# A change to a kernel

A Trainium2 kernel in raw Bass for eight cores. Each change is traced through the code before it is run; then its result is given, and at the end why.

## The inputs

The reference program's inputs, by name, type and shape, before any split over the cores:

~~~text
L0_attn_hidden_states: float32 [4, 2048, 2048]
L0_attn_w_q: float32 [128, 2048]
L0_attn_w_k: float32 [128, 2048]
L0_attn_w_v: float32 [128, 2048]
L0_attn_w_o: float32 [2048, 128]
L0_attn_gate: float32 [1]
L0_attn_M: float32 [128, 128]
L0_attn_z: float32 [128]
L0_ffn_w_gate: float32 [8192, 2048]
L0_ffn_w_up: float32 [8192, 2048]
L0_ffn_w_down: float32 [2048, 8192]
~~~

## The kernel

This version passes the check below. Parts that the changes do not touch are left out, as marked.

~~~python
import numpy as np
import concourse.bass as bass
import concourse.mybir as mybir
from concourse.bass_utils import run_bass_kernel_spmd
from contextlib import ExitStack
F32 = mybir.dt.float32
BF16 = mybir.dt.bfloat16
F16 = mybir.dt.float16
F8 = mybir.dt.float8e4
U16 = mybir.dt.uint16
Alu = mybir.AluOpType
Act = mybir.ActivationFunctionType
Axis = mybir.AxisListType
B, S, H, D, I = 4, 2048, 2048, 128, 8192
T = 1024
HT = T // 2
NC = H // 128
NG = I // 2048
EPS_ATT = 1e-6
EPS_LN = 1e-5
W_UNIT = 2.0 ** -14
A_UNIT = 2.0 ** -6
W_MAX = 6.0 * W_UNIT
A_MAX = 7.5 * A_UNIT
ROUND_512 = 1.5 * 2.0 ** 32
STICKY = 2.0 ** 110
TINY = 2.0 ** -100
SILU_SCALE = 2.0 ** 16
Y_SCALE = 2.0 ** 32
EXP_BITS = 0x7F80
ALL_BITS = 0x7FFF
KV_ORDER = (0, 1, 4, 5, 2, 3, 6, 7)
def units():
    order = [("gu", 0, t) for t in range(NC)]
    for g in range(NG):
        if g + 1 < NG:
            order += [("gu", g + 1, t) for t in range(NC)]
        order += [("dn", g, j) for j in range(NC // 2)]
    return order
UNITS = units()
NU = len(UNITS)
def gu_index(v):
    if 0 <= v < NU and UNITS[v][0] == "gu":
        return UNITS[v][1] * NC + UNITS[v][2]
    return None
def dn_index(v):
    if 0 <= v < NU and UNITS[v][0] == "dn":
        return (UNITS[v][1] * (NC // 2) + UNITS[v][2]) * 4
    return None
def gu_unit(n):
    return [v for v in range(NU) if gu_index(v) == n][0]
def dn_unit(e):
    return [v for v in range(NU) if dn_index(v) == e - e % 4][0]
LAST = (NG - 1) * NC * 2
DN_ALL = NG * NC * 2
def part_buffer(e):
    return e % 2 if e % (2 * NC) < 4 else e % 4
def part_uses(e, b):
    return sum(1 for k in range(e) if part_buffer(k) == b)
def slots_to_quantize(u):
    if not 0 <= u < NU:
        return []
    kind, g, t = UNITS[u]
    if kind == "gu" and g > 0:
        return [(g - 1) * NC + t]
    if kind == "dn" and g == NG - 2:
        return [(NG - 1) * NC + 2 * t, (NG - 1) * NC + 2 * t + 1]
    return []
def build_program():
    nc = bass.Bass("TRN2", target_bir_lowering=False)
    xown = nc.dram_tensor("xown", [NC, 128, T], F32, kind="ExternalInput").ap()
    xprev = nc.dram_tensor("xprev", [NC, 128, T], F32, kind="ExternalInput").ap()
    wqA = nc.dram_tensor("wqA", [128, H], F32, kind="ExternalInput").ap()
    wkA = nc.dram_tensor("wkA", [128, H], F32, kind="ExternalInput").ap()
    wvA = nc.dram_tensor("wvA", [128, H], F32, kind="ExternalInput").ap()
    woA = nc.dram_tensor("woA", [128, H], F32, kind="ExternalInput").ap()
    Mm = nc.dram_tensor("Mm", [D, D], F32, kind="ExternalInput").ap()
    zv = nc.dram_tensor("zv", [D, 1], F32, kind="ExternalInput").ap()
    gate = nc.dram_tensor("gate", [128, 1], F32, kind="ExternalInput").ap()
    cflag = nc.dram_tensor("cflag", [128, 1], F32, kind="ExternalInput").ap()
    umask = nc.dram_tensor("umask", [128, 128], F32, kind="ExternalInput").ap()
    identf = nc.dram_tensor("identf", [128, 128], F32, kind="ExternalInput").ap()
    swapf = nc.dram_tensor("swapf", [128, 128], F32, kind="ExternalInput").ap()
    onesh = nc.dram_tensor("onesh", [128, 128], F32, kind="ExternalInput").ap()
    wgA = nc.dram_tensor("wgA", [NG, NC, 128, H], F32, kind="ExternalInput").ap()
    wuA = nc.dram_tensor("wuA", [NG, NC, 128, H], F32, kind="ExternalInput").ap()
    wdA = nc.dram_tensor("wdA", [NG, NC, 128, H], F32, kind="ExternalInput").ap()
    yout = nc.dram_tensor("y", [8, 128, H], F32, kind="ExternalOutput").ap()
    resd = nc.dram_tensor("resd", [NC // 2, 128, 8, 2, 128], F32, kind="Internal").ap()
    with ExitStack() as st:
        sem = lambda n: st.enter_context(nc.semaphore(n))
        sb = lambda n, shp, dt=F32: st.enter_context(nc.sbuf_tensor(n, shp, dt))
        XQ = sb("XQ", [128, NC * T], BF16)
        INTER = sb("INTER", [128, NC * T])
        IQ = sb("IQ", [128, NC * T], BF16)
        WST = [sb("WST0", [128, 4096]), sb("WST1", [128, 4096])]
        ABS = sb("ABS", [128, 4096], BF16)
        Y16 = sb("Y16", [128, 4096], F16)
        WQ = [sb("WQ0", [128, 4096], BF16), sb("WQ1", [128, 4096], BF16)]
        YB = sb("YB", [128, 2 * HT])
        IM = sb("IM", [128, 4 * T], BF16)
        IABS, IRUN, IEM, IINV = (IM[:, i * T:(i + 1) * T] for i in range(4))
        Q8 = sb("Q8", [128, T], F8)
        AM = [sb("AM0", [128, 256], BF16), sb("AM1", [128, 256], BF16)]
        AMX = sb("AMX", [128, 256], BF16)
        WEM = sb("WEM", [128, 256], BF16)
        WINV = sb("WINV", [128, 256], BF16)
        swapb = sb("swapb", [128, 128], BF16)
        bank = [st.enter_context(nc.psum_tensor(f"bank{i}", [128, 512], F32)) for i in range(8)]
        psP, psI = bank[6], bank[7]
        kvbank = lambda k: bank[k % 4][:, (k // 4) * 256:(k // 4 + 1) * 256]
        rbank = (bank[3], bank[4], bank[5], bank[7])
        turn_bank = lambda n: (bank[0], bank[3], bank[4], bank[5])[n % 4] if n < NC else psI
        islot = lambda t: INTER[:, t * T:(t + 1) * T]
        ihalf = lambda t, hf: INTER[:, t * T + hf * HT:t * T + (hf + 1) * HT]
        ps = lambda p: bank[p % 6]
# ... lines 117 to 121 left out
        lobf = lambda ap: ap.bitcast(BF16).rearrange("p (n two) -> p n two", two=2)[:, :, 0]
        wtile = lambda v, i: WST[v % 2][:, i * 2048:(i + 1) * 2048]
        pair3 = lambda ap: ap.rearrange("p (i c m) -> p i c m", i=2, m=128)
        part = [YB[:, 0:HT], YB[:, HT:2 * HT], IABS[:].bitcast(F32), IRUN[:].bitcast(F32)]
        ypart = lambda e: part[part_buffer(e)]
        words = lambda a, n: IQ[:, 2 * a:2 * (a + n)].bitcast(F32)
        halfs = lambda a, n: IQ[:, 2 * a:2 * a + n]
        mwords = lambda a, n: IM[:, 2 * a:2 * (a + n)].bitcast(F32)
# ... lines 130 to 159 left out
        yt = INTER[:].rearrange("p (j k m) -> p j k m", k=8, m=256)
# ... lines 161 to 164 left out
        avg = [YB[:, 644 + 16 * b:648 + 16 * b] for b in range(4)]
        fvar = [YB[:, 648 + 16 * b:650 + 16 * b] for b in range(4)]
        fstd = [YB[:, 650 + 16 * b:652 + 16 * b] for b in range(4)]
        off = YB[:, 704:712]
        yres = [words(2048 * k, 2048) for k in range(4)] + [WST[k // 2][:, (k % 2) * 2048:(k % 2 + 1) * 2048] for k in range(4)]
        d_const = sem("d_const")
        d_turn = [sem(f"d_turn{i}") for i in range(6)]
        d_wat = [sem(f"d_wat{i}") for i in range(4)]
        d_x = [sem(f"d_x{c}") for c in range(NC)]
        d_w = [[sem(f"d_w{s}{i}") for i in range(2)] for s in range(2)]
        d_acc = [sem(f"d_acc{i}") for i in range(4)]
        d_rl = [sem(f"d_rl{j}") for j in range(NC // 2)]
        d_out = sem("d_out")
        wat_cast, w_sum, w_mean, cst_bf, neg_set, zero_set, gate_sig, gate_two = (
# ... lines 179 to 201 left out
        iq_y, iq_c, iq_o = sem("iq_y"), sem("iq_c"), sem("iq_o")
        dn_mm, dn_cp, dn_add = sem("dn_mm"), sem("dn_cp"), sem("dn_add")
        t_mm, t_cp = sem("t_mm"), sem("t_cp")
        y_sq, y_tot, y_avg, y_msq, y_var, y_rec, y_std, y_off, y_nrm_s, y_nrm_v = (
            sem("y_sq"), sem("y_tot"), sem("y_avg"), sem("y_msq"), sem("y_var"), sem("y_rec"), sem("y_std"),
            sem("y_off"), sem("y_nrm_s"), sem("y_nrm_v"))
        def multiplied(h, v):
            if gu_index(v) is not None:
                h.wait_ge(gu_mm, 2 * gu_index(v) + 2)
            else:
                h.wait_ge(dn_mm, dn_index(v) + 4)
        def down_read(h, n):
            h.wait_ge(dn_cp, min(n, LAST))
            if n > LAST:
                h.wait_ge(dn_add, 2 * (n - LAST))
        def bank_read(h, p):
            if p >= 0:
                if gu_index(p // 4) is not None:
                    h.wait_ge(i_mul, 2 * gu_index(p // 4) + (p % 4) // 2 + 1)
                else:
                    down_read(h, dn_index(p // 4) + p % 4 + 1)
        with nc.Block() as blk:
            @blk.sync
            def _(h):
                def load(v, i):
                    kind, g, t = UNITS[v]
                    if kind == "gu":
                        src = (wgA, wuA)[i][g, t]
                    else:
                        src = wdA[g, 2 * t + i]
                    if v >= 2:
                        h.wait_ge(w_y, 2 * (v - 2) + i + 1)
                    h.dma_start(out=wtile(v, i), in_=src).then_inc(d_w[v % 2][i], 16)
                def load_xp(c):
                    if c >= 8:
                        h.wait_ge(wat_cast, (c - 8) // 2 + 1)
                    h.dma_start(out=islot(c), in_=xprev[c]).then_inc(d_x[c], 16)
# ... lines 239 to 269 left out
                for n in range(2 * NC):
                    h.wait_ge(t_cp, n + 1)
                    c, hf = n % NC, n // NC
                    h.dma_start(out=resd[c // 2][:, 4 * hf:4 * hf + 4, c % 2, :],
                                in_=turned[n % 6].rearrange("p (k m) -> p k m", m=128)).then_inc(d_turn[n % 6], 16)
                for v in range(5, NU):
                    for i in range(2):
                        load(v, i)
                    if UNITS[v - 4][0] == "dn" and UNITS[v - 4][1] == NG - 2:
                        j = UNITS[v - 4][2]
                        e = (NG - 2) * NC * 2 + 4 * j
                        h.wait_ge(iq_y, (NG - 1) * NC + 2 * j + 2)
                        for k in range(e, e + 4):
                            h.wait_ge(d_acc[part_buffer(k)], 16 * (part_uses(k, part_buffer(k)) + 1))
                        h.dma_start(out=yt[:, j], in_=resd[j].rearrange("p k i m -> p k (i m)")).then_inc(d_rl[j], 16)
                for k in range(8):
                    if k % 2 == 0:
                        h.wait_ge(y_nrm_s, k // 2 + 1)
                    else:
                        h.wait_ge(y_nrm_v, k // 2 + 1)
                    h.dma_start(out=yout[k], in_=yres[k]).then_inc(d_out, 16)
                h.wait_ge(d_out, 16 * 8)
            @blk.tensor
            def _(h):
                def perm_weights(v):
                    h.wait_ge(w_am, v + 1)
                    if v >= 1:
                        h.wait_ge(w_max, v)
                    h.matmul(psP[:, (v % 2) * 256:(v % 2 + 1) * 256], swapb[:], AM[v % 2][:],
                             start=True, stop=True).then_inc(w_perm, 1)
                def perm_x(hf):
                    h.wait_ge(x_run, (hf + 1) * (NC - 1))
                    if hf > 0:
                        h.wait_ge(x_max, hf)
                    h.matmul(psI[:], swapb[:], IRUN[:, hf * HT:(hf + 1) * HT], start=True, stop=True).then_inc(x_perm, 1)
                def perm_inter(g, hf):
                    h.wait_ge(i_run, (g + 1) * (NC - 1))
                    if hf > 0 or g > 0:
                        h.wait_ge(i_max, 2 * g + hf)
                    h.matmul(psI[:], swapb[:], IRUN[:, hf * HT:(hf + 1) * HT], start=True, stop=True).then_inc(i_perm, 1)
                def turn(n):
                    c, hf = n % NC, n // NC
                    tb = turn_bank(n)
                    h.wait_ge(ln_nrm, n + 1)
                    if n >= NC:
                        h.wait_ge(t_cp, n)
                    elif n >= 4:
                        h.wait_ge(t_cp, n - 3)
                    for q in range(4):
                        mm = h.transpose(tb[:, q * 128:(q + 1) * 128], ihalf(c, hf)[:, q * 128:(q + 1) * 128], ident_s)
                    mm.then_inc(t_mm, 1)
                def clear_kv():
                    for k in range(4):
                        h.matmul(bank[k][:], zeros[:, 0:128], zeros, start=True, stop=False)
# ... lines 324 to 421 left out
                for n in range(NC):
                    turn(n)
                perm_x(1)
                h.wait_ge(ln_var, 2)
                h.wait_ge(t_cp, NC)
                h.wait_ge(w_q, 2)
                for c in range(NC):
                    h.wait_ge(xq_o, c + 1)
# ... lines 430 to 433 left out
                                      start=(c == 0), stop=(c == NC - 1))
                        if c == NC - 1:
                            mm.then_inc(gu_mm, 1)
                    turn(NC + c)
                bank_read(h, 1)
                for c in range(NC):
                    xs = XQ[:, c * T + HT:c * T + 2 * HT]
# ... lines 441 to 444 left out
                for v in range(2, NU):
# ... lines 446 to 467 left out
                    else:
# ... lines 469 to 471 left out
                        for b in range(4):
                            e = e0 + b
                            bank_read(h, 4 * v + b - 6)
                            if b == 0:
                                h.wait_ge(iq_o, (g + 1) * NC)
                            for q in range(2):
                                k = 2 * b + q
                                dst = psD(e)[:, q * 256:(q + 1) * 256].rearrange("p (i m) -> p i m", i=2)
                                for c in range(NC):
                                    mm = h.matmul(dst, src[:, c * T + k * 128:c * T + (k + 1) * 128], w3[:, :, c, :],
                                                  start=(c == 0), stop=(c == NC - 1))
                            mm.then_inc(dn_mm, 1)
                            if b == 2 and after_group:
                                perm_inter(UNITS[v - 1][1], 0)
                            if b == 3:
                                if after_group:
                                    perm_inter(UNITS[v - 1][1], 1)
                                if v + 2 < NU:
                                    perm_weights(v + 2)
            @blk.scalar
            def _(h):
                def weight_abs(v, i):
                    h.wait_ge(d_w[v % 2][i], 16 * (v // 2 + 1))
                    if v >= 1:
                        h.wait_ge(w_am, v)
                    h.activation(ABS[:, i * 2048:(i + 1) * 2048], hi_of(wtile(v, i)), Act.Abs).then_inc(w_abs, 1)
                def weight_sticky(v, i):
                    h.activation(lobf(wtile(v, i)), lo16(wtile(v, i)), Act.Copy, scale=STICKY).then_inc(w_stk, 1)
                def silu(n, hf):
                    h.wait_ge(gu_mm, 2 * n + hf + 1)
                    if n >= NC:
                        h.wait_ge(iq_y, n - NC + 1)
                    elif n == 0 and hf == 0:
                        h.wait_ge(xq_y, NC)
                    h.activation(ihalf(n % NC, hf), psG(n, hf)[:], Act.Silu, scale=SILU_SCALE).then_inc(i_silu, 1)
                def inter_abs(n):
                    g, t = n // NC, n % NC
                    h.wait_ge(i_mul, 2 * n + 2)
                    if t == 0:
                        if g == 0:
                            h.wait_ge(x_inv, 2)
                        else:
                            h.wait_ge(i_inv, g)
                        if g >= 2:
                            h.wait_ge(d_acc[3], 16 * part_uses((g - 1) * 2 * NC, 3))
                        dst = IRUN
                    else:
                        if n >= 2:
                            h.wait_ge(i_run, g * (NC - 1) + t - 1)
                        if t == 1 and g >= 2:
                            h.wait_ge(d_acc[2], 16 * part_uses((g - 1) * 2 * NC, 2))
                        dst = IABS
                    h.activation(dst[:], hi_of(islot(t)), Act.Abs).then_inc(i_abs, 1)
                def down_copy(e):
                    h.wait_ge(dn_mm, e + 1)
                    b, g = part_buffer(e), e // (2 * NC)
                    if part_uses(e, b) > 0:
                        h.wait_ge(d_acc[b], 16 * part_uses(e, b))
                    if b == 2:
                        h.wait_ge(i_run, (g + 2) * (NC - 1))
                    if b == 3:
                        h.wait_ge(i_inv, g + 2)
                    h.activation(ypart(e), psD(e)[:], Act.Copy, scale=Y_SCALE).then_inc(dn_cp, 1)
                def y_square(e):
                    j, b = (e - LAST) // 4, (e - LAST) % 4
                    if e == LAST:
                        for i in range(2):
                            h.wait_ge(d_acc[i], 16 * part_uses(LAST, i))
                    for k in (2 * b, 2 * b + 1):
                        h.wait_ge(dn_add, 8 * j + k + 1)
                        if 8 * j + k >= 2:
                            h.wait_ge(y_sq, 8 * j + k - 1)
                        h.activation(junk[k % 2], yt[:, j, k, :], Act.Square, accum_out=ysum(k, 1, j)).then_inc(y_sq, 1)
                def turn_copy(n):
                    h.wait_ge(t_mm, n + 1)
                    if n >= 6:
                        h.wait_ge(d_turn[n % 6], 16 * (n // 6))
                    elif n < 4:
                        h.wait_ge(r_mm, 2 * NC)
                    h.activation(turned[n % 6], turn_bank(n)[:], Act.Copy).then_inc(t_cp, 1)
                def cast_xp(c):
                    h.wait_ge(d_x[c], 16)
                    h.activation(xbf(c), islot(c), Act.Copy).then_inc(xp_cast, 1)
                def square(n):
                    h.wait_ge(r_ev, n + 1)
                    if n >= 4:
                        h.wait_ge(ln_sum, n - 3)
                    h.activation(lsq[n % 4], ihalf(n % NC, n // NC), Act.Square).then_inc(r_sq, 1)
                def root(hf):
                    h.wait_ge(ln_rec, hf + 1)
                    h.activation(rstd[hf], var[hf], Act.Sqrt).then_inc(ln_std, 1)
                def norm_abs(hf, c):
                    n = hf * NC + c
                    h.wait_ge(ln_nrm, n + 1)
                    if c == 0:
                        dst = IRUN[:, hf * HT:(hf + 1) * HT]
                    else:
                        if c >= 3:
                            h.wait_ge(x_run, hf * (NC - 1) + c - 2)
                        elif hf > 0:
                            h.wait_ge(x_run, NC - 1)
                        dst = IABS[:, (c % 2) * HT:(c % 2 + 1) * HT]
                    h.activation(dst, hi_of(ihalf(c, hf)), Act.Abs).then_inc(x_abs, 1)
# ... lines 575 to 623 left out
                h.wait_ge(o_tr, 8)
                h.activation(obf[:, HT:2 * HT], bank[0][:], Act.Copy).then_inc(o_cp, 1)
                for n in range(4):
                    square(n)
# ... lines 628 to 639 left out
                for c in range(NC):
                    norm_abs(1, c)
                    turn_copy(c)
                weight_sticky(3, 0)
                for c in range(NC):
                    turn_copy(NC + c)
                    if c == 7:
                        weight_sticky(3, 1)
                silu(0, 0)
                silu(0, 1)
                inter_abs(0)
                silu(1, 0)
                for v in range(3, NU + 2):
                    w, u = v - 2, v - 1
                    if gu_index(w) is not None:
                        silu(gu_index(w), 1)
                    elif dn_index(w) is not None and w < NU - 1:
                        for e in range(dn_index(w) + 2, dn_index(w) + 4):
                            (down_copy if e < LAST else y_square)(e)
                    if v + 1 < NU:
                        weight_abs(v + 1, 0)
                    if gu_index(w) is not None:
                        inter_abs(gu_index(w))
                    if v + 1 < NU:
                        weight_abs(v + 1, 1)
                    if gu_index(u) is not None:
                        silu(gu_index(u), 0)
                    elif dn_index(u) is not None and u < NU - 1:
                        e = dn_index(u)
                        (down_copy if e < LAST else y_square)(e)
                    if v + 1 < NU:
                        weight_sticky(v + 1, 0)
                    if dn_index(u) is not None and u < NU - 1:
                        e = dn_index(u) + 1
                        (down_copy if e < LAST else y_square)(e)
                    if v + 1 < NU:
                        weight_sticky(v + 1, 1)
                for b in range(4):
                    y_square(DN_ALL - 4 + b)
                    h.wait_ge(y_rec, b + 1)
                    h.activation(fstd[b], fvar[b], Act.Sqrt).then_inc(y_std, 1)
                    h.wait_ge(y_off, b + 1)
                    h.wait_ge(iq_o, NG * NC)
                    h.activation(yres[2 * b].rearrange("p (j m) -> p j m", m=256), yt[:, :, 2 * b, :], Act.Identity,
                                 bias=off[:, b:b + 1], scale=fstd[b][:, 0:1]).then_inc(y_nrm_s, 1)
            @blk.vector
            def _(h):
                def tree1(v):
                    a = pair3(ABS[:])
                    h.wait_ge(w_abs, 2 * v + 2)
                    h.tensor_tensor(a[:, :, 0:8], a[:, :, 0:8], a[:, :, 8:16], Alu.max).then_inc(w_l1, 1)
                def tree2(v):
                    a = pair3(ABS[:])
                    h.wait_ge(w_l1, v + 1)
                    h.tensor_tensor(a[:, :, 0:4], a[:, :, 0:4], a[:, :, 4:8], Alu.max).then_inc(w_l2, 1)
                def tree3(v):
                    a = pair3(ABS[:])
                    h.wait_ge(w_l2, v + 1)
                    h.tensor_tensor(a[:, :, 0:2], a[:, :, 0:2], a[:, :, 2:4], Alu.max).then_inc(w_l3, 1)
                def tree4(v):
                    a = pair3(ABS[:])
                    h.wait_ge(w_l3, v + 1)
                    if v >= 2:
                        h.wait_ge(w_max, v - 1)
                        h.wait_ge(w_perm, v - 1)
                    h.tensor_tensor(AM[v % 2][:].rearrange("p (i m) -> p i m", m=128), a[:, :, 0], a[:, :, 1],
                                    Alu.max).then_inc(w_am, 1)
                def weight_max(v):
                    h.wait_ge(w_perm, v + 1)
                    h.scalar_tensor_tensor(AMX[:], AM[v % 2][:], TINY, psP[:, (v % 2) * 256:(v % 2 + 1) * 256],
                                           Alu.max, Alu.max).then_inc(w_max, 1)
                def weight_pow(v):
                    h.wait_ge(w_max, v + 1)
                    if v > 0:
                        h.wait_ge(w_q, v)
                    h.tensor_scalar(WINV[:].bitcast(U16), AMX[:].bitcast(U16), ALL_BITS, EXP_BITS,
                                    Alu.bitwise_xor, Alu.bitwise_and).then_inc(w_inv, 1)
                    h.tensor_single_scalar(WEM[:].bitcast(U16), AMX[:].bitcast(U16), EXP_BITS,
                                           Alu.bitwise_and).then_inc(w_em, 1)
                def weight_div(v, i):
                    h.wait_ge(w_inv, v + 1)
                    h.wait_ge(w_stk, 2 * v + i + 1)
                    inv = WINV[:, i * 128:(i + 1) * 128].unsqueeze(1).broadcast_to([128, NC, 128])
                    h.scalar_tensor_tensor(Y16[:, i * 2048:(i + 1) * 2048].rearrange("p (c m) -> p c m", m=128),
                                           wtile(v, i).rearrange("p (c m) -> p c m", m=128), W_UNIT * 2.0, inv,
                                           Alu.mult, Alu.mult).then_inc(w_y, 1)
                def weight_round(v):
                    h.wait_ge(w_y, 2 * v + 2)
                    h.tensor_scalar(Y16[:].bitcast(U16), Y16[:].bitcast(U16), ROUND_512, -ROUND_512,
                                    Alu.add, Alu.add).then_inc(w_mag, 1)
                def weight_clip(v):
                    h.wait_ge(w_mag, v + 1)
                    h.tensor_scalar(Y16[:], Y16[:], W_MAX, -W_MAX, Alu.min, Alu.max).then_inc(w_clip, 1)
                def weight_mul(v):
                    h.wait_ge(w_clip, v + 1)
                    h.wait_ge(w_em, v + 1)
                    if v >= 2:
                        multiplied(h, v - 2)
                    em = WEM[:].rearrange("p (i m) -> p i m", m=128).unsqueeze(2).broadcast_to([128, 2, NC, 128])
                    h.tensor_tensor(pair3(WQ[v % 2][:]), pair3(Y16[:]), em, Alu.mult).then_inc(w_q, 1)
                def x_scale(hf):
                    sl = slice(hf * HT, (hf + 1) * HT)
                    h.wait_ge(x_perm, hf + 1)
                    h.scalar_tensor_tensor(IRUN[:, sl], IRUN[:, sl], TINY, psI[:], Alu.max, Alu.max).then_inc(x_max, 1)
                    h.wait_ge(x_max, hf + 1)
                    h.tensor_single_scalar(IEM[:, sl].bitcast(U16), IRUN[:, sl].bitcast(U16), EXP_BITS,
                                           Alu.bitwise_and).then_inc(x_em, 1)
                    h.tensor_scalar(IINV[:, sl].bitcast(U16), IRUN[:, sl].bitcast(U16), ALL_BITS, EXP_BITS,
                                    Alu.bitwise_xor, Alu.bitwise_and).then_inc(x_inv, 1)
                def x_div(c):
                    h.wait_ge(x_inv, 2)
                    if c > 0:
                        h.wait_ge(xq_c, c)
                    h.scalar_tensor_tensor(Q8[:], islot(c), A_UNIT * 2.0, IINV[:], Alu.mult, Alu.mult,
                                           saturate=False).then_inc(xq_y, 1)
                def x_clip(c):
                    h.wait_ge(xq_y, c + 1)
                    h.tensor_scalar(xbf(c), Q8[:], A_MAX, -A_MAX, Alu.min, Alu.max).then_inc(xq_c, 1)
                def x_mul(c):
                    h.wait_ge(xq_c, c + 1)
                    h.wait_ge(x_em, 2)
                    h.tensor_tensor(xbf(c), xbf(c), IEM[:], Alu.mult).then_inc(xq_o, 1)
# ... lines 762 to 776 left out
                def inter_dst(k):
                    return (XQ if k // NC == NG - 1 else IQ)[:, (k % NC) * T:(k % NC + 1) * T]
                def inter_div(k):
                    h.wait_ge(i_inv, k // NC + 1)
                    if k > 0:
                        h.wait_ge(iq_c, k)
                    h.scalar_tensor_tensor(Q8[:], islot(k % NC), A_UNIT * 2.0, IINV[:], Alu.mult, Alu.mult,
                                           saturate=False).then_inc(iq_y, 1)
                def inter_clip(k):
                    g, t = k // NC, k % NC
                    h.wait_ge(iq_y, k + 1)
                    if t == 0 and 1 <= g < NG - 1:
                        h.wait_ge(dn_mm, 2 * NC * g)
                    if t == 0 and g == NG - 1:
                        h.wait_ge(gu_mm, 2 * NC * NG)
                    h.tensor_scalar(inter_dst(k), Q8[:], A_MAX, -A_MAX, Alu.min, Alu.max).then_inc(iq_c, 1)
                def inter_mul(k):
                    h.wait_ge(iq_c, k + 1)
                    h.wait_ge(i_em, k // NC + 1)
                    h.tensor_tensor(inter_dst(k), inter_dst(k), IEM[:], Alu.mult).then_inc(iq_o, 1)
                def mul(n, hf):
                    dst = ihalf(n % NC, hf)
                    h.wait_ge(i_silu, 2 * n + hf + 1)
                    h.tensor_tensor(dst, dst, psU(n, hf)[:], Alu.mult).then_inc(i_mul, 1)
                def run_max(n):
                    g, t = n // NC, n % NC
                    if t == 0:
                        return
                    h.wait_ge(i_abs, n + 1)
                    if t > 1:
                        h.wait_ge(i_run, g * (NC - 1) + t - 1)
                    h.tensor_tensor(IRUN[:], IRUN[:], IABS[:], Alu.max).then_inc(i_run, 1)
                def y_add(e):
                    j, b = (e - LAST) // 4, (e - LAST) % 4
                    h.wait_ge(dn_mm, e + 1)
                    h.wait_ge(d_rl[j], 16)
                    if e == LAST:
                        for i in range(2):
                            h.wait_ge(d_acc[i], 16 * part_uses(LAST, i))
                    for q in range(2):
                        k = 2 * b + q
                        h.scalar_tensor_tensor(yt[:, j, k, :], psD(e)[:, q * 256:(q + 1) * 256], Y_SCALE, yt[:, j, k, :],
                                               Alu.mult, Alu.add, accum_out=ysum(k, 0, j)).then_inc(dn_add, 1)
                def y_statistics(b):
                    h.wait_ge(y_sq, 8 * (NC // 2) - 6 + 2 * b)
                    h.wait_ge(dn_add, 8 * (NC // 2) - 6 + 2 * b)
                    h.tensor_reduce(tot[b], sums[:, 32 * b:32 * (b + 1)].rearrange("p (r j) -> p r j", j=8), Axis.X,
                                    Alu.add).then_inc(y_tot, 1)
                    h.wait_ge(y_tot, b + 1)
                    h.tensor_single_scalar(avg[b], tot[b], 1.0 / H, Alu.mult).then_inc(y_avg, 1)
                    h.wait_ge(y_avg, b + 1)
                    mean, square = avg[b][:, 0:4:2], avg[b][:, 1:4:2]
                    h.tensor_tensor(tot[b][:, 0:2], mean, mean, Alu.mult).then_inc(y_msq, 1)
                    h.wait_ge(y_msq, b + 1)
                    h.scalar_tensor_tensor(fvar[b], square, EPS_LN, tot[b][:, 0:2], Alu.add, Alu.subtract).then_inc(y_var, 1)
                    h.wait_ge(y_var, b + 1)
                    h.reciprocal(fvar[b], fvar[b]).then_inc(y_rec, 1)
                    h.wait_ge(y_std, b + 1)
                    h.scalar_tensor_tensor(off[:, b:b + 1], avg[b][:, 0:1], -1.0, fstd[b][:, 0:1], Alu.mult,
                                           Alu.mult).then_inc(y_off, 1)
                def quantize(v):
                    weight_max(v)
                    weight_pow(v)
                    weight_div(v, 0)
                    weight_div(v, 1)
                    weight_round(v)
                    weight_clip(v)
                def tree(v):
                    tree1(v)
                    tree2(v)
                    tree3(v)
                    tree4(v)
                def kv_sigma(i):
                    k = KV_ORDER[i]
                    h.wait_ge(k_exp, i + 1)
                    h.tensor_single_scalar(pex[i % 2], pex[i % 2], 1.0, Alu.min).then_inc(k_min, 1)
                    h.wait_ge(k_min, i + 1)
                    h.scalar_tensor_tensor(skm[k], kvbank(k)[:, 0:128], 0.0, pex[i % 2], Alu.max, Alu.add).then_inc(k_sig, 1)
                def scan(k):
                    pa, po = bank[4 + k % 2], bank[6 + k % 2]
# ... lines 857 to 881 left out
                def mean_low(hf):
                    h.wait_ge(m_hi, hf + 1)
                    h.tensor_tensor(mlo[hf], bank[1 + hf][:], mhi[hf], Alu.subtract).then_inc(m_lo, 1)
                def variance(hf):
                    h.wait_ge(ln_sum, (hf + 1) * NC)
                    h.tensor_single_scalar(var[hf], bank[1 + hf][:], EPS_LN, Alu.add).then_inc(ln_var, 1)
                    h.wait_ge(ln_var, hf + 1)
                    h.reciprocal(var[hf], var[hf]).then_inc(ln_rec, 1)
                def norm_run(hf, c):
                    n, sl = hf * (NC - 1) + c, slice(hf * HT, (hf + 1) * HT)
                    h.wait_ge(x_abs, hf * NC + c + 1)
                    if c > 1:
                        h.wait_ge(x_run, n - 1)
                    h.tensor_tensor(IRUN[:, sl], IRUN[:, sl], IABS[:, (c % 2) * HT:(c % 2 + 1) * HT],
                                    Alu.max).then_inc(x_run, 1)
# ... lines 897 to 990 left out
                for v in range(3, NU + 2):
                    w, u = v - 2, v - 1
                    slots = slots_to_quantize(u)
                    group_ends = gu_index(w) is not None and gu_index(w) % NC == NC - 1
                    if gu_index(w) is not None:
                        mul(gu_index(w), 1)
                    elif dn_index(w) is not None and w < NU - 1:
                        for e in range(dn_index(w) + 2, dn_index(w) + 4):
                            if e >= LAST:
                                y_add(e)
                    if group_ends:
                        if v < NU:
                            weight_max(v)
# ... lines 1004 to 1033 left out
                    else:
# ... lines 1035 to 1041 left out
                            inter_clip(k)
                        if v < NU:
                            weight_div(v, 0)
                        for k in slots[:1]:
                            inter_mul(k)
                        for k in slots[1:]:
                            inter_div(k)
# ... lines 1049 to 1068 left out
                            weight_mul(v)
                    if gu_index(u) is not None:
                        mul(gu_index(u), 0)
                    elif dn_index(u) is not None and u < NU - 1:
                        for e in range(dn_index(u), dn_index(u) + 2):
                            if e >= LAST:
                                y_add(e)
                for b in range(4):
                    y_add(DN_ALL - 4 + b)
                    y_statistics(b)
                    k = 2 * b + 1
                    h.tensor_scalar(yres[k].rearrange("p (j m) -> p j m", m=256), yt[:, :, k, :], avg[b][:, 2:3],
                                    fstd[b][:, 1:2], Alu.subtract, Alu.mult).then_inc(y_nrm_v, 1)
            @blk.gpsimd
            def _(h):
                for i in range(6):
                    h.wait_ge(d_turn[i], 16 * len(range(i, 2 * NC, 6)))
                for e in range(LAST):
                    j, b = (e // 4) % (NC // 2), e % 4
                    if e >= 2 * NC and j == 0 and b == 0:
                        for i in range(4):
                            h.wait_ge(d_acc[i], 16 * part_uses(e, i))
                    h.wait_ge(dn_cp, e + 1)
                    h.dma_start(out=resd[j][:, 2 * (e % 4):2 * (e % 4) + 2].rearrange("p k i m -> p (k i m)"), in_=ypart(e),
                                accum_op=Alu.add).then_inc(d_acc[part_buffer(e)], 16)
    return nc
_NC_CACHE = [None]
def rows_of_h(a):
    a = a.reshape((64, 2, 16) + a.shape[1:])
    return np.moveaxis(a, (2, 1, 0), (0, 1, 2)).reshape((16, 128) + a.shape[3:])
# ... lines 1099 to 1109 left out
    def up_tiles(w):
        w = f(w).reshape(NG, 64, 2, 16, 64, 2, 16)
        return np.ascontiguousarray(w.transpose(0, 3, 5, 4, 6, 2, 1)).reshape(NG, NC, 128, H)
    def down_tiles(w):
        w = f(w).reshape(64, 2, 16, NG, 64, 2, 16)
        return np.ascontiguousarray(w.transpose(3, 2, 5, 4, 6, 1, 0)).reshape(NG, NC, 128, H)
# ... lines 1116 to 1141 left out
~~~

## The check

Each version is built for the chip and then run in the instruction-level simulator with its race detector on. The run must end, and the outputs must be finite and agree with the reference within bounds. A version can fail by a data race, a semaphore race, a deadlock, NaN or inf, wrong values, a read of memory that it has not written, or a refusal by the build. The simulator fills memory that was never written with NaN and refuses most reads of bytes that still belong to an earlier tile. The race detector takes semaphore waits and drains, with what follows from them, as order. Queue order serves between TensorE's matmuls and transposes, except in the row-tile case below; on another engine it does not order a compute instruction's write after an earlier compute instruction's read, whatever the distance. It also counts as data races, when nothing orders them, two engines on one PSUM bank and 32-partition quadrant, reads included; two matmuls from different row tiles of one tiling mode into one bank and quadrant; and two Pool instructions in which different Q7 cores both read or both write the same 16 partitions, the cores being counted from each operand's start partition. A wait on an engine's compute instruction covers its earlier compute instructions. Most reads of SBUF or PSUM bytes last written under another tensor's name are refused, padding included.

## Change 1, to the kernel above

~~~diff
--- before.py
+++ after.py
@@ -54,9 +54,9 @@
 LAST = (NG - 1) * NC * 2
 DN_ALL = NG * NC * 2
 def part_buffer(e):
-    return e % 2 if e % (2 * NC) < 4 else e % 4
+    return (e // 2) % 2
 def part_uses(e, b):
-    return sum(1 for k in range(e) if part_buffer(k) == b)
+    return sum(1 for k in range(0, e - e % 2, 2) if part_buffer(k) == b)
 def slots_to_quantize(u):
     if not 0 <= u < NU:
         return []
@@ -110,7 +110,7 @@
         psP, psI = bank[6], bank[7]
         kvbank = lambda k: bank[k % 4][:, (k // 4) * 256:(k // 4 + 1) * 256]
         rbank = (bank[3], bank[4], bank[5], bank[7])
-        turn_bank = lambda n: (bank[0], bank[3], bank[4], bank[5])[n % 4] if n < NC else psI
+        turn_bank = lambda n: (bank[0], bank[3], bank[4], bank[5])[n % 4] if n < NC + 8 else psI
         islot = lambda t: INTER[:, t * T:(t + 1) * T]
         ihalf = lambda t, hf: INTER[:, t * T + hf * HT:t * T + (hf + 1) * HT]
         ps = lambda p: bank[p % 6]
@@ -122,8 +122,9 @@
         lobf = lambda ap: ap.bitcast(BF16).rearrange("p (n two) -> p n two", two=2)[:, :, 0]
         wtile = lambda v, i: WST[v % 2][:, i * 2048:(i + 1) * 2048]
         pair3 = lambda ap: ap.rearrange("p (i c m) -> p i c m", i=2, m=128)
-        part = [YB[:, 0:HT], YB[:, HT:2 * HT], IABS[:].bitcast(F32), IRUN[:].bitcast(F32)]
-        ypart = lambda e: part[part_buffer(e)]
+        part = [YB[:], IM[:, 0:2 * T].bitcast(F32)]
+        ypair = lambda e: part[part_buffer(e)]
+        ypart = lambda e: ypair(e)[:, (e % 2) * HT:(e % 2 + 1) * HT]
         words = lambda a, n: IQ[:, 2 * a:2 * (a + n)].bitcast(F32)
         halfs = lambda a, n: IQ[:, 2 * a:2 * a + n]
         mwords = lambda a, n: IM[:, 2 * a:2 * (a + n)].bitcast(F32)
@@ -172,7 +173,7 @@
         d_wat = [sem(f"d_wat{i}") for i in range(4)]
         d_x = [sem(f"d_x{c}") for c in range(NC)]
         d_w = [[sem(f"d_w{s}{i}") for i in range(2)] for s in range(2)]
-        d_acc = [sem(f"d_acc{i}") for i in range(4)]
+        d_acc = [sem(f"d_acc{i}") for i in range(2)]
         d_rl = [sem(f"d_rl{j}") for j in range(NC // 2)]
         d_out = sem("d_out")
         wat_cast, w_sum, w_mean, cst_bf, neg_set, zero_set, gate_sig, gate_two = (
@@ -279,16 +280,17 @@
                         j = UNITS[v - 4][2]
                         e = (NG - 2) * NC * 2 + 4 * j
                         h.wait_ge(iq_y, (NG - 1) * NC + 2 * j + 2)
-                        for k in range(e, e + 4):
+                        for k in (e, e + 2):
                             h.wait_ge(d_acc[part_buffer(k)], 16 * (part_uses(k, part_buffer(k)) + 1))
                         h.dma_start(out=yt[:, j], in_=resd[j].rearrange("p k i m -> p k (i m)")).then_inc(d_rl[j], 16)
-                for k in range(8):
+                for n in range(16):
+                    k, i = n // 2, n % 2
                     if k % 2 == 0:
-                        h.wait_ge(y_nrm_s, k // 2 + 1)
+                        h.wait_ge(y_nrm_s, k + i + 1)
                     else:
-                        h.wait_ge(y_nrm_v, k // 2 + 1)
-                    h.dma_start(out=yout[k], in_=yres[k]).then_inc(d_out, 16)
-                h.wait_ge(d_out, 16 * 8)
+                        h.wait_ge(y_nrm_v, k + i)
+                    h.dma_start(out=yout[k][:, i * T:(i + 1) * T], in_=yres[k][:, i * T:(i + 1) * T]).then_inc(d_out, 16)
+                h.wait_ge(d_out, 16 * 16)
             @blk.tensor
             def _(h):
                 def perm_weights(v):
@@ -311,7 +313,7 @@
                     c, hf = n % NC, n // NC
                     tb = turn_bank(n)
                     h.wait_ge(ln_nrm, n + 1)
-                    if n >= NC:
+                    if n >= NC + 8:
                         h.wait_ge(t_cp, n)
                     elif n >= 4:
                         h.wait_ge(t_cp, n - 3)
@@ -422,8 +424,10 @@
                 for n in range(NC):
                     turn(n)
                 perm_x(1)
+                for n in range(NC, NC + 8):
+                    turn(n)
                 h.wait_ge(ln_var, 2)
-                h.wait_ge(t_cp, NC)
+                h.wait_ge(t_cp, NC + 8)
                 h.wait_ge(w_q, 2)
                 for c in range(NC):
                     h.wait_ge(xq_o, c + 1)
@@ -434,7 +438,8 @@
                                       start=(c == 0), stop=(c == NC - 1))
                         if c == NC - 1:
                             mm.then_inc(gu_mm, 1)
-                    turn(NC + c)
+                    if c < 8:
+                        turn(NC + 8 + c)
                 bank_read(h, 1)
                 for c in range(NC):
                     xs = XQ[:, c * T + HT:c * T + 2 * HT]
@@ -480,14 +485,13 @@
                                 for c in range(NC):
                                     mm = h.matmul(dst, src[:, c * T + k * 128:c * T + (k + 1) * 128], w3[:, :, c, :],
                                                   start=(c == 0), stop=(c == NC - 1))
+                                    if b == 2 and after_group and (q, c) == (0, 4):
+                                        perm_inter(UNITS[v - 1][1], 0)
+                                    if b == 2 and after_group and (q, c) == (1, 8):
+                                        perm_inter(UNITS[v - 1][1], 1)
+                                if b == 3 and q == 0 and v + 2 < NU:
+                                    perm_weights(v + 2)
                             mm.then_inc(dn_mm, 1)
-                            if b == 2 and after_group:
-                                perm_inter(UNITS[v - 1][1], 0)
-                            if b == 3:
-                                if after_group:
-                                    perm_inter(UNITS[v - 1][1], 1)
-                                if v + 2 < NU:
-                                    perm_weights(v + 2)
             @blk.scalar
             def _(h):
                 def weight_abs(v, i):
@@ -513,13 +517,13 @@
                         else:
                             h.wait_ge(i_inv, g)
                         if g >= 2:
-                            h.wait_ge(d_acc[3], 16 * part_uses((g - 1) * 2 * NC, 3))
+                            h.wait_ge(d_acc[1], 16 * part_uses((g - 1) * 2 * NC, 1))
                         dst = IRUN
                     else:
                         if n >= 2:
                             h.wait_ge(i_run, g * (NC - 1) + t - 1)
                         if t == 1 and g >= 2:
-                            h.wait_ge(d_acc[2], 16 * part_uses((g - 1) * 2 * NC, 2))
+                            h.wait_ge(d_acc[1], 16 * part_uses((g - 1) * 2 * NC, 1))
                         dst = IABS
                     h.activation(dst[:], hi_of(islot(t)), Act.Abs).then_inc(i_abs, 1)
                 def down_copy(e):
@@ -527,16 +531,14 @@
                     b, g = part_buffer(e), e // (2 * NC)
                     if part_uses(e, b) > 0:
                         h.wait_ge(d_acc[b], 16 * part_uses(e, b))
-                    if b == 2:
+                    if b == 1:
                         h.wait_ge(i_run, (g + 2) * (NC - 1))
-                    if b == 3:
                         h.wait_ge(i_inv, g + 2)
                     h.activation(ypart(e), psD(e)[:], Act.Copy, scale=Y_SCALE).then_inc(dn_cp, 1)
                 def y_square(e):
                     j, b = (e - LAST) // 4, (e - LAST) % 4
                     if e == LAST:
-                        for i in range(2):
-                            h.wait_ge(d_acc[i], 16 * part_uses(LAST, i))
+                        h.wait_ge(d_acc[0], 16 * part_uses(LAST, 0))
                     for k in (2 * b, 2 * b + 1):
                         h.wait_ge(dn_add, 8 * j + k + 1)
                         if 8 * j + k >= 2:
@@ -640,48 +642,60 @@
                 for c in range(NC):
                     norm_abs(1, c)
                     turn_copy(c)
+                for n in range(NC, NC + 8):
+                    turn_copy(n)
                 weight_sticky(3, 0)
-                for c in range(NC):
-                    turn_copy(NC + c)
-                    if c == 7:
-                        weight_sticky(3, 1)
+                for n in range(NC + 8, 2 * NC):
+                    turn_copy(n)
+                weight_sticky(3, 1)
                 silu(0, 0)
                 silu(0, 1)
                 inter_abs(0)
                 silu(1, 0)
                 for v in range(3, NU + 2):
                     w, u = v - 2, v - 1
+                    last = dn_index(w) is not None and dn_index(w) >= LAST
                     if gu_index(w) is not None:
                         silu(gu_index(w), 1)
-                    elif dn_index(w) is not None and w < NU - 1:
-                        for e in range(dn_index(w) + 2, dn_index(w) + 4):
-                            (down_copy if e < LAST else y_square)(e)
+                    elif dn_index(w) is not None and not last:
+                        down_copy(dn_index(w) + 2)
                     if v + 1 < NU:
                         weight_abs(v + 1, 0)
                     if gu_index(w) is not None:
                         inter_abs(gu_index(w))
+                    elif dn_index(w) is not None and not last:
+                        down_copy(dn_index(w) + 3)
                     if v + 1 < NU:
                         weight_abs(v + 1, 1)
                     if gu_index(u) is not None:
                         silu(gu_index(u), 0)
-                    elif dn_index(u) is not None and u < NU - 1:
-                        e = dn_index(u)
-                        (down_copy if e < LAST else y_square)(e)
+                    elif dn_index(u) is not None and dn_index(u) < LAST:
+                        down_copy(dn_index(u))
+                    if last and w < NU - 1:
+                        y_square(dn_index(w))
+                        y_square(dn_index(w) + 1)
                     if v + 1 < NU:
                         weight_sticky(v + 1, 0)
-                    if dn_index(u) is not None and u < NU - 1:
-                        e = dn_index(u) + 1
-                        (down_copy if e < LAST else y_square)(e)
+                    if dn_index(u) is not None and dn_index(u) < LAST:
+                        down_copy(dn_index(u) + 1)
+                    if last and w < NU - 1:
+                        y_square(dn_index(w) + 2)
                     if v + 1 < NU:
                         weight_sticky(v + 1, 1)
+                    if last and w < NU - 1:
+                        y_square(dn_index(w) + 3)
+                y_square(DN_ALL - 4)
                 for b in range(4):
-                    y_square(DN_ALL - 4 + b)
                     h.wait_ge(y_rec, b + 1)
                     h.activation(fstd[b], fvar[b], Act.Sqrt).then_inc(y_std, 1)
+                    if b < 3:
+                        y_square(DN_ALL - 3 + b)
                     h.wait_ge(y_off, b + 1)
                     h.wait_ge(iq_o, NG * NC)
-                    h.activation(yres[2 * b].rearrange("p (j m) -> p j m", m=256), yt[:, :, 2 * b, :], Act.Identity,
-                                 bias=off[:, b:b + 1], scale=fstd[b][:, 0:1]).then_inc(y_nrm_s, 1)
+                    for i in range(2):
+                        h.activation(yres[2 * b][:, i * T:(i + 1) * T].rearrange("p (j m) -> p j m", m=256),
+                                     yt[:, 4 * i:4 * i + 4, 2 * b, :], Act.Identity,
+                                     bias=off[:, b:b + 1], scale=fstd[b][:, 0:1]).then_inc(y_nrm_s, 1)
             @blk.vector
             def _(h):
                 def tree1(v):
@@ -811,8 +825,7 @@
                     h.wait_ge(dn_mm, e + 1)
                     h.wait_ge(d_rl[j], 16)
                     if e == LAST:
-                        for i in range(2):
-                            h.wait_ge(d_acc[i], 16 * part_uses(LAST, i))
+                        h.wait_ge(d_acc[0], 16 * part_uses(LAST, 0))
                     for q in range(2):
                         k = 2 * b + q
                         h.scalar_tensor_tensor(yt[:, j, k, :], psD(e)[:, q * 256:(q + 1) * 256], Y_SCALE, yt[:, j, k, :],
@@ -831,9 +844,15 @@
                     h.scalar_tensor_tensor(fvar[b], square, EPS_LN, tot[b][:, 0:2], Alu.add, Alu.subtract).then_inc(y_var, 1)
                     h.wait_ge(y_var, b + 1)
                     h.reciprocal(fvar[b], fvar[b]).then_inc(y_rec, 1)
+                def y_result(b):
                     h.wait_ge(y_std, b + 1)
                     h.scalar_tensor_tensor(off[:, b:b + 1], avg[b][:, 0:1], -1.0, fstd[b][:, 0:1], Alu.mult,
                                            Alu.mult).then_inc(y_off, 1)
+                    k = 2 * b + 1
+                    for i in range(2):
+                        h.tensor_scalar(yres[k][:, i * T:(i + 1) * T].rearrange("p (j m) -> p j m", m=256),
+                                        yt[:, 4 * i:4 * i + 4, k, :], avg[b][:, 2:3], fstd[b][:, 1:2], Alu.subtract,
+                                        Alu.mult).then_inc(y_nrm_v, 1)
                 def quantize(v):
                     weight_max(v)
                     weight_pow(v)
@@ -994,10 +1013,6 @@
                     group_ends = gu_index(w) is not None and gu_index(w) % NC == NC - 1
                     if gu_index(w) is not None:
                         mul(gu_index(w), 1)
-                    elif dn_index(w) is not None and w < NU - 1:
-                        for e in range(dn_index(w) + 2, dn_index(w) + 4):
-                            if e >= LAST:
-                                y_add(e)
                     if group_ends:
                         if v < NU:
                             weight_max(v)
@@ -1042,6 +1057,8 @@
                             inter_clip(k)
                         if v < NU:
                             weight_div(v, 0)
+                        if dn_index(w) is not None and dn_index(w) >= LAST and w < NU - 1:
+                            y_add(dn_index(w) + 3)
                         for k in slots[:1]:
                             inter_mul(k)
                         for k in slots[1:]:
@@ -1069,28 +1086,27 @@
                             weight_mul(v)
                     if gu_index(u) is not None:
                         mul(gu_index(u), 0)
-                    elif dn_index(u) is not None and u < NU - 1:
-                        for e in range(dn_index(u), dn_index(u) + 2):
-                            if e >= LAST:
-                                y_add(e)
+                    elif dn_index(u) is not None and LAST <= dn_index(u) and u < NU - 1:
+                        for e in range(dn_index(u), dn_index(u) + 3):
+                            y_add(e)
+                y_add(DN_ALL - 4)
                 for b in range(4):
-                    y_add(DN_ALL - 4 + b)
                     y_statistics(b)
-                    k = 2 * b + 1
-                    h.tensor_scalar(yres[k].rearrange("p (j m) -> p j m", m=256), yt[:, :, k, :], avg[b][:, 2:3],
-                                    fstd[b][:, 1:2], Alu.subtract, Alu.mult).then_inc(y_nrm_v, 1)
+                    if b < 3:
+                        y_add(DN_ALL - 3 + b)
+                    y_result(b)
             @blk.gpsimd
             def _(h):
                 for i in range(6):
                     h.wait_ge(d_turn[i], 16 * len(range(i, 2 * NC, 6)))
-                for e in range(LAST):
-                    j, b = (e // 4) % (NC // 2), e % 4
+                for e in range(0, LAST, 2):
+                    j, b = (e // 4) % (NC // 2), (e // 2) % 2
                     if e >= 2 * NC and j == 0 and b == 0:
-                        for i in range(4):
+                        for i in range(2):
                             h.wait_ge(d_acc[i], 16 * part_uses(e, i))
-                    h.wait_ge(dn_cp, e + 1)
-                    h.dma_start(out=resd[j][:, 2 * (e % 4):2 * (e % 4) + 2].rearrange("p k i m -> p (k i m)"), in_=ypart(e),
-                                accum_op=Alu.add).then_inc(d_acc[part_buffer(e)], 16)
+                    h.wait_ge(dn_cp, e + 2)
+                    h.dma_start(out=resd[j][:, 4 * b:4 * b + 4].rearrange("p k i m -> p (k i m)"), in_=ypair(e),
+                                accum_op=Alu.add).then_inc(d_acc[b], 16)
     return nc
 _NC_CACHE = [None]
 def rows_of_h(a):
~~~

### Trace

1. The diff in order.
   - `part_buffer`/`part_uses`: two pair buffers instead of four.
   - `turn_bank`: turns 16 to 23 use banks 0, 3, 4, 5 instead of `psI`.
   - `part`, `ypair`, `ypart`: buffer 0 is `YB`, buffer 1 is `IM[:, 0:2*T]`.
   - `d_acc`: two semaphores.
   - Sync: `d_rl` guards and 16 output DMAs.
   - TensorE: turns 16 to 23 before the first gate matmuls; `perm_inter` and `perm_weights` inside the down matmuls.
   - ScalarE: `inter_abs`, `down_copy`, `y_square` waits, loop order, tail.
   - VectorE: `y_add` placement, `y_result`, two result halves per k.
   - Pool: one accumulating DMA per pair.

2. Numbers. NC=16, NG=4, NU=96, LAST=96, DN_ALL=128. The down units are 32–39, 56–63, 80–87 and 88–95. `part_buffer(e)` gives 0,0,1,1 per unit. `part_uses(5,0)` and `part_uses(4,0)` both iterate over k=0,2 and give 1, so both halves of a pair wait for the same value. `part_uses(32,1)` is 8.

3. Shapes. `YB` has 1024 words. `IM[:, 0:2048]` in bf16 seen as F32 is also 1024 words, and is exactly IABS plus IRUN. `ypart` slices 512. The DMA target `resd[j][:, 4*b:4*b+4]` is 4·2·128 = 1024 words. Pair b=1 (e=2,3) covers k=4..7, the blocks that `2*(e%4)` addressed before. Addresses agree.

4. Can two DMAs of one buffer be in flight on one semaphore? Pool waits `dn_cp, e + 2`. The copy for the next use of b first waits `d_acc[b], 16 * part_uses(e, b)`. At e=4 that is 16, the full first DMA; at e=92 it is 16·23. So one DMA is in flight per semaphore, as the Trainium skill's DMA page advises, and each of these full counts means landed data. At e=32 and 64 Pool waits for both buffers at 128 and 256, ordering accumulates into the same `resd[j]` across groups.

5. Is buffer 1 free at e=2, which formerly went to YB? `down_copy(2)` waits `i_run` 2·15=30 and `i_inv` 2. `i_inv` follows both reads of IRUN through `perm_inter` if `inter_scale` has the form of `x_scale`; its lines are left out, and the earlier code put the same `i_inv` wait before writing IRUN. IABS's reader is `run_max`, covered by `i_run`. In reverse, `inter_abs(32)` writes IRUN after `d_acc[1]` 128 and t=1 writes IABS after the same; for g=3 it is 256. Each covers the whole pair buffer.

6. Can the new `i_inv` wait at e=2 deadlock? Unit 32 runs on TensorE; at b=2, (0,4), `perm_inter(1,0)` waits `i_run` 30. That needs `inter_abs(31)` in ScalarE iteration 33 (w=31), preceded by `silu(31,1)` and `weight_abs(34,0)`, whose `w_am` 34 comes from `tree4(33)`, an earlier iteration. Nothing there needs `dn_mm` of b=2. `perm_inter(1,1)` waits `i_max` 3, VectorE's first half. `down_copy(2)` comes in iteration 34, after all this. The cycle does not close.

7. Does a permutation inside an accumulation spoil it? It writes bank 7 (`psI`), weights write bank 6, and down outputs rest on `psD`, whose definition is left out while `bank_read` keeps a distance of six, as `ps` does with banks 0–5. The PSUM page limits `first_mm` clearing to its own bank. `mm` is not reassigned by the helpers, so `mm.then_inc(dn_mm, 1)` stays on the last c=15, q=1 matmul.

8. `perm_weights(v+2)` now precedes the fourth `dn_mm` of unit v. It waits `w_am` v+3 and `w_max` v+2, made in VectorE iteration v+1. Printed VectorE work before that needs at most unit v−1, as `y_add(dn_index(v-1)+3)` does. The three `y_add` calls for unit v fall at the end of iteration v+1. ScalarE's `weight_abs(v+2, ...)` is preceded by copies of unit v−1. Clear, apart from the left-out VectorE lines.

9. Turns. `turn(16)` waits `t_cp` 13, so turn 12 has been read from bank 0; `turn(23)` waits 20. The gate matmuls wait `t_cp` 24 before writing banks 0–5. `turn(24)` in `psI` waits `t_cp` 24 and follows `xq_o` 1, hence `x_max` 2, the last read of `perm_x(1)`. `ln_var` reads banks 1 and 2, which no turn touches. `ln_nrm` 17 to 24 already exists, since `perm_x(1)` needs `norm_abs(1,15)`.

10. Order on ScalarE: `weight_sticky(3,1)` now needs `turn_copy(31)`, thus turn 31 at c=7 and `xq_o` 8; formerly turn 23 stood at c=7. `weight_sticky(3,0)` needs turn 23, which waits for neither `w_q` nor `xq_o`. Slot reuse in `turned` keeps its `d_turn` wait: n=16 waits 32 on `d_turn[4]`, from turns 4 and 10. No cycle.

11. Reload. For e=64 sync waits `d_acc[0]` and `d_acc[1]` at 16·17, both pairs of that unit; for j=7, e=92, 16·24. These, with Pool's group waits, cover every accumulate into `resd[j]`.

12. Final group, `y_add` order: iteration 89 gives 96, 97, 98; iteration 90 gives 99, then 100–102; iteration 96 gives 123; after the loop 124. The sequence increases, so `dn_add` counts stay valid. The branch is in the `else` at the level of `if group_ends`; intervening lines are left out. TensorE unit 90, b=1 waits p=4·88+3, `dn_add` 8, issued in iteration 90 before that unit's `weight_mul`. ScalarE iteration 90 squares 96–99; `y_square(99)` waits `dn_add` 8, whose printed predecessor `weight_div(90,0)` uses a sticky of iteration 89. `YB` scratch is protected by `d_acc[0]` 16·24, now the entire YB.

13. Tail. `y_square(124)` gives `y_sq` 58, which `y_statistics(0)` awaits. VectorE raises `y_rec`, issues `y_add(125)`, then awaits `y_std`. ScalarE raises `y_std`, then squares 125 on `dn_add` 60, then waits `y_off`. At b=3 no square follows and `y_sq` 64 is present. `y_result` reads yt after `dn_add` 58+2b and `y_avg` in `y_statistics`, so the same-engine read has a semaphore.

14. Output waits: k=0, i=0,1 need `y_nrm_s` 1, 2; k=6 needs 7, 8; k=1 needs `y_nrm_v` 1, 2; k=7 needs 7, 8. Halves of 1024 match j 0–3 and 4–7, and `d_out` ends at 256.

15. Weighing: no fault has been found. The riskiest access is the earlier write into IABS/IRUN at e=2, closed by `h.wait_ge(i_inv, g + 2)` with the `i_run` wait, and no cycle appears from it. The remaining doubt is in left-out VectorE lines. The forecast is a pass.

Verdict before the run: it passes the check (chance of passing: 84 in 100).

### Result

The version passed the check. It also gave the right result on a Trainium2 chip.

## Why change 1 passed

A near version failed with a data race:

~~~text
RaceCondition: Single-core race (core 0)
READ(IQ) without proper synchronization with prior op WRITE(IQ) which is Activation instruction #904, but this READ is only synchronized with Activation instructions through #903. The current op is SDMA packets on HWDGE queue of SP (qSPDynamicHW) engines 0,1,2,3,4,5,6,7,8,9,10,11,12,13,14,15 (#278 on engine 0).
Prior Instruction I-12713 : ACT Activation out=[dt.float32@IQ_set+1024:[[8192, 128], [1, 1024]]] in=[dt.float32@INTER_set+8192:[[16384, 128], [2048, 4], [1, 256]], dt.float32@YB_set+704:[[1024, 128], [1, 1]], dt.float32@YB_set+650:[[1024, 128], [1, 1]], 0] func=ActivationFunctionType.Identity  update:S[y_nrm_s]++1
[cut]
~~~

From that version to this one (the hunks that bear on the fault; 3 others are left out):

~~~diff
--- before.py
+++ after.py
@@ -284,11 +284,12 @@
                             h.wait_ge(d_acc[part_buffer(k)], 16 * (part_uses(k, part_buffer(k)) + 1))
                         h.dma_start(out=yt[:, j], in_=resd[j].rearrange("p k i m -> p k (i m)")).then_inc(d_rl[j], 16)
-                for k in range(8):
+                for n in range(16):
+                    k, i = n // 2, n % 2
                     if k % 2 == 0:
-                        h.wait_ge(y_nrm_s, k // 2 + 1)
+                        h.wait_ge(y_nrm_s, k + i + 1)
                     else:
-                        h.wait_ge(y_nrm_v, k // 2 + 1)
-                    h.dma_start(out=yout[k], in_=yres[k]).then_inc(d_out, 16)
-                h.wait_ge(d_out, 16 * 8)
+                        h.wait_ge(y_nrm_v, k + i)
+                    h.dma_start(out=yout[k][:, i * T:(i + 1) * T], in_=yres[k][:, i * T:(i + 1) * T]).then_inc(d_out, 16)
+                h.wait_ge(d_out, 16 * 16)
             @blk.tensor
             def _(h):
~~~

The change splits each result tensor into two halves, so `y_nrm_s` and `y_nrm_v` rise by two for each `b`. The sync engine must count in halves too. It does: with `k, i = n // 2, n % 2`, an even k waits `y_nrm_s, k + i + 1` and an odd k waits `y_nrm_v, k + i`, so k=0 needs 1 then 2 and k=7 needs 7 then 8. Each DMA reads only its half, `yres[k][:, i * T:(i + 1) * T]`.

The near version shows what that prevents. It already wrote the ScalarE halves with two increments, but waited `y_nrm_s, k // 2 + 1` and sent all of `yres[k]`. For k=0 that is 1, the first half only. The message names the unordered write: `IQ_set+1024` from `INTER_set+8192`, which is b=0, i=1 (j=4 to 7), with `off` at `YB_set+704` and `fstd[0]` at `YB_set+650`; the wait covered #903 and not #904. The rule comes from the message: a wait orders only the instructions its count covers.

For the shared buffer over IABS and IRUN, the waits `i_run` and `i_inv` stand before the copies, and `d_acc[1]` before the next `inter_abs` writes.

The trace in hindsight. The forecast was right. Step 14 decided the place of the near fault: its waits recount as 1, 2 for k=0 and k=1, as 7, 8 for k=6 and k=7, and `d_out` ends at 16·16 = 256. Step 15 ranked the IABS/IRUN write as riskier; step 5 closes that with `i_run` 30 and `i_inv` 2. Step 5 leaned on the left-out `inter_scale`, step 7 on `psD`, and steps 8 and 12 on left-out VectorE lines. The pass settles those doubts for the simulator, and the chip run gave the right result.

To carry over. When one producing instruction is split into two that increment the same semaphore, recount every wait on it and check that each consumer reads only the part its count covers.
